# A change to a kernel

A Trainium2 kernel in raw Bass. Each change is traced through the code before it is run; then its result is given, and at the end why.

## The inputs

The reference program's inputs, by name, type and shape:

~~~text
x: float32 [32, 128, 128]
ctx_1024: float32 [32, 128, 128]
mask_BxS2_if1: int32 [32, 128]
mask_BxS2_ik1: int32 [32, 128]
L0_xattn_W0: float32 [128, 128]
L0_xattn_W1: float32 [128, 128]
L0_ffn_router_w: float32 [8, 128]
L0_ffn_w1: float32 [8, 512, 128]
L0_ffn_b1: float32 [8, 512]
L0_ffn_w2: float32 [8, 128, 512]
L0_ffn_b2: float32 [8, 128]
L1_xattn_Wq: float32 [128, 128]
L1_xattn_bq: float32 [128]
L1_xattn_Wk: float32 [128, 128]
L1_xattn_bk: float32 [128]
L1_xattn_Wv: float32 [128, 128]
L1_xattn_bv: float32 [128]
L1_xattn_Wp: float32 [128, 128]
L1_xattn_bp: float32 [128]
L1_ffn_router_w: float32 [8, 128]
L1_ffn_router_b: float32 [8]
L1_ffn_W: float32 [8, 128, 256]
L1_ffn_V: float32 [8, 128, 256]
L1_ffn_W_out: float32 [8, 256, 128]
L2_xattn_ln1_w: float32 [128]
L2_xattn_ln1_b: float32 [128]
L2_xattn_ln2_w: float32 [128]
L2_xattn_ln2_b: float32 [128]
L2_xattn_Wq: float32 [128, 1024]
L2_xattn_Wkv: float32 [128, 2048]
L2_xattn_Wo: float32 [1024, 128]
L2_ffn_gate_w: float32 [128, 8]
L2_ffn_gate_up_w: float32 [8, 128, 512]
L2_ffn_down_w: float32 [8, 256, 128]
L3_xattn_Wq_w: float32 [128, 128]
L3_xattn_Wq_b: float32 [128]
L3_xattn_Wk_w: float32 [128, 128]
L3_xattn_Wk_b: float32 [128]
L3_ffn_gate_w: float32 [128, 8]
L3_ffn_w1: float32 [8, 128, 512]
L3_ffn_b1: float32 [8, 512]
L3_ffn_w2: float32 [8, 512, 128]
L3_ffn_b2: float32 [8, 128]
~~~

## The kernel

This version passes the check below. Parts that the changes do not touch are left out, as marked.

~~~python
from contextlib import ExitStack
import concourse.bass as bass
from concourse import mybir
import numpy as np
ALU = mybir.AluOpType
ACT = mybir.ActivationFunctionType
AX = mybir.AxisListType
F32 = mybir.dt.float32
BF16 = mybir.dt.bfloat16
I32 = mybir.dt.int32
U32 = mybir.dt.uint32
F32R = mybir.dt.float32r
# ... lines 13 to 15 left out
G = 4
# ... lines 17 to 25 left out
SCATTERED = (1, 3,)
# ... lines 27 to 53 left out
        self.counter.value = self.base + turns * len(self.names)
# ... lines 55 to 57 left out
    def link(self, ins=None):
        self.eng.drain()
class Counter:
    def __init__(self, sem):
        self.sem, self.value = sem, 0
# ... lines 63 to 69 left out
        self.PE, self.ACT, self.DVE, self.POOL = (Steps(c, n) for c, n in zip(counters, (pe, act, dve, pool)))
# ... lines 71 to 73 left out
def build(nc, A, out):
    with ExitStack() as top:
# ... lines 76 to 129 left out
        W = 4
# ... lines 131 to 152 left out
        rows_here = counter("rows_here")
        pairs_here = [counter(f"pairs_here{w}") for w in range(W)]
# ... lines 155 to 238 left out
                for c in stream_counters:
                    dve.drain().then_inc(c[2].sem, 1)
                dve.memset(ones[:, :], 1.0)
                dve.memset(braw[:, :], 0.0).then_inc(dve_done.sem, 1)
                dve.wait_ge(mask_words.sem, 16)
                dve.tensor_scalar(mask_b, mask_i, 0.0, MASKED, ALU.is_equal, ALU.mult).then_inc(mask_made.sem, 1)
            @block.tensor
            def _(pe):
                for c in stream_counters:
                    pe.drain().then_inc(c[0].sem, 1)
            @block.scalar
            def _(act):
                for c in stream_counters:
                    act.drain().then_inc(c[1].sem, 1)
                for w in range(W):
                    act.dma_start(group(CT, w), group_rows("ctx_1024", 0, w)).then_inc(ctx_loaded[w].sem, 16)
                act.dma_start(wsmall[:, 0, :], A["L0_xattn_W0"]).then_inc(first_weights.sem, 16)
                act.dma_start(wsmall[:, 1, :], A["L0_xattn_W1"]).then_inc(first_weights.sem, 16)
        dve_done.value, pool_done.value = 1, 4
        for cs in stream_counters:
            for c in cs:
                c.value = 1
        def load_the_rest(sp, bsp, mbf, mraw):
            def load(dst, src, by_element=False, c=loaded):
                sp.dma_start(dst, src, allow_slow_non_contiguous=by_element).then_inc(c.sem, 16)
                c.value += 16
            for w in range(W):
                sp.wait_ge(ctx_loaded[w].sem, 16)
                sp.dma_start(group(CT, W + w), group_rows("ctx_1024", 1, w)).then_inc(ctx_loaded[w].sem, 16)
                sp.wait_ge(x_loaded[w].sem, 16)
                sp.dma_start(group(X, W + w), group_rows("x", 1, w)).then_inc(x_loaded[w].sem, 16)
            for name, width in BIAS_PARTS:
                at = BIAS_AT[name][0] // P
                src = A[name] if len(A[name].shape) == 1 else A[name].rearrange("e f -> (e f)")
                load(braw[:, at:at + width // P], src.rearrange("(p c) -> p c", p=P), c=split_raw)
            load(braw[0:E, NBC - 1:NBC], A["L1_ffn_router_b"].rearrange("(e a) -> e a", a=1), c=split_raw)
            for m, name in enumerate(("mask_BxS2_if1", "mask_BxS2_ik1")):
                load(mraw[:, m, :], A[name].rearrange("b (q c) -> (b q) c", c=B), c=split_raw)
            for i, name in enumerate(("L0_ffn_b1", "L3_ffn_b1")):
                n = E * H1 // P
                load(b1raw[i * n:(i + 1) * n, :], A[name].rearrange("e (c f) -> (e c) f", f=P))
            sp.dma_start(SETB1[:, 0:E * H1].rearrange("p (c h) -> p c h", h=P), A["L0_ffn_w1"].rearrange("e (c p) h -> p (e c) h", p=P)).then_inc(weights_b.sem, 16)
            sp.dma_start(SETB2[:, :].rearrange("p (e f) -> p e f", e=E), A["L0_ffn_w2"].rearrange("e h f -> h e f")).then_inc(weights_b.sem, 16)
            for i, name in enumerate(("L1_xattn_Wq", "L1_xattn_Wk", "L1_xattn_Wv", "L1_xattn_Wp",
                                      "L3_xattn_Wq_w", "L3_xattn_Wk_w")):
                load(wraw[:, i, :], A[name])
            load(router[:, 1, :], A["L1_ffn_router_w"].rearrange("e h -> h e"), True)
            load(router[:, 2, :], A["L2_ffn_gate_w"])
            load(router[:, 3, :], A["L3_ffn_gate_w"])
            for i, name in enumerate(("L3_xattn_Wq_b", "L3_xattn_Wk_b", "L2_xattn_ln1_w", "L2_xattn_ln1_b",
                                      "L2_xattn_ln2_w", "L2_xattn_ln2_b")):
                load(cols[:, i:i + 1], A[name].rearrange("(p a) -> p a", a=1))
            sp.wait_ge(bias_split_made.sem, 3)
            for k in range(3):
                for name, width in BIAS_PARTS + [("router_b", P)]:
                    at = BIAS_AT.get(name, (ROUTER_B_AT,))[0]
                    sp.dma_start(bias_dram[k, at:at + width].rearrange("(p c) -> p c", p=P),
                                 bsp[:, k, at // P:(at + width) // P]).then_inc(bias_stored.sem, 16)
            sp.wait_ge(masks_split_made.sem, 1)
            sp.dma_start(mask_dram[1, :].rearrange("(p c) -> p c", p=P), mbf[:, 1, :]).then_inc(bias_stored.sem, 16)
            bias_stored.value = 16 * (3 * (len(BIAS_PARTS) + 1) + 1)
            sp.wait_ge(bias_stored.sem, bias_stored.value)
            sp.dma_start(rows3[:, :], bias_dram[:, :]).then_inc(rows_loaded.sem, 16)
            sp.wait_ge(loaded.sem, loaded.value)
        rows_loaded.value, weights_b.value = 16, 32
        R_SMALL = 0
        R_ROUTER = R_SMALL + 4 * P
        def seed_scales(ch, dve, rstd, work):
            half, sq = work[:, 0, :], work[:, 1, :]
            bits = work[:, 2, :].bitcast(I32)
            dve.tensor_scalar(half, sq, -0.5, None, ALU.mult)
            ch.link(dve.tensor_scalar(bits, sq.bitcast(I32), 1, None, ALU.logical_shift_right))
            ch.link(dve.tensor_scalar(rstd.bitcast(I32), bits, -1.0, RSQRT_SEED, ALU.mult, ALU.add))
        def refine_scales(ch, dve, rstd, work):
            half, sq = work[:, 0, :], work[:, 1, :]
            ch.link(dve.tensor_tensor(sq, rstd, rstd, ALU.mult))
            ch.link(dve.tensor_tensor(sq, sq, half, ALU.mult))
            ch.link(dve.scalar_tensor_tensor(rstd, sq, 1.5, rstd, ALU.add, ALU.mult))
        def norm_scales(ch, dve, var, rstd, work):
            ch.link(dve.tensor_scalar(work[:, 1, :], var, EPS, None, ALU.add))
# ... lines 319 to 333 stand in the diff
                if free:
                    free(w)
                for j in range(G):
                    n = w * G + j
# ... lines 338 to 350 stand in the diff
                if ctx:
                    ctx_copied[w].value += TURNS
        def combine(dve, ch, g, layer):
            slots = CHOICES[layer]
            for k in range(slots):
                for j in range(G):
                    t = g * G + j
                    xt = flat(X[:, bass.ds(t, 1), :])
                    row = YY[:, bass.ds(t, 1), k, :] if layer in SCATTERED and slots == 2 else (XN, Y1)[k][:, bass.ds(t, 1), :]
                    ins = dve.scalar_tensor_tensor(xt, flat(row), WT[:, k, bass.ds(t, 1)], xt, ALU.mult, ALU.add)
                ch.link(ins)
        def x_tile(g):
            return lambda j: flat(X[:, bass.ds(g * G + j, 1), :])
        def tile_in(t):
            return lambda j: t[:, j, :]
        TAIL = dict(pe=["turn_tail", "logits"], act=["tail_turned", "tail_kept"], dve=["tail_normed", "logits_kept"])
        def norm_tiles(ph):
            return {"stats": sb_in(ph, "norm_stats", [P, W * G, 6]), "mv": sb_in(ph, "mean_var", [P, W * G, 2]),
                    "rstd": sb_in(ph, "rstd", [P, W * G]), "work": sb_in(ph, "newton", [P, 3, W * G])}
        def tail_tiles(ph, rows, turned):
            return {"rows": rows, "turned": turned, "mx": sb_in(ph, "tail_max", [P, G, E]),
                    "ix": sb_in(ph, "tail_index", [P, G, E], U32), "lg": sb_in(ph, "tail_logits", [P, G, E])}
        def tail_norms(dve, ch, i, SS, st, T, free=None):
            norm_all(dve, ch, st, lambda w: x_tile(i * W + w), lambda w: tile_in(T[w]["tl"]["rows"]),
                     lambda w, ins: ins.then_inc(SS[w].dve.sem, SS[w].DVE.tick("tail_normed")), free)
        def tail_dve(dve, ch, g, i, S, tl, logits_bank):
            dve.wait_ge(S.pe.sem, S.PE.at(i, "logits"))
            ch.link(dve.tensor_copy(flat(tl["lg"][:, :, :]), logits_bank[:, 0:G * E]))
            for j in range(G):
                ins = dve.max(tl["mx"][:, j, :], tl["lg"][:, j, :])
            ch.link(ins)
            for j in range(G):
                ins = dve.max_index(tl["ix"][:, j, :], tl["mx"][:, j, :], tl["lg"][:, j, :])
            dve.tensor_copy(flat(group(MX, g)), flat(tl["mx"][:, :, :]))
            dve.tensor_copy(flat(group(LG, g)), flat(tl["lg"][:, :, :]))
            ch.link()
            dve.tensor_copy(flat(group(IX, g)), flat(tl["ix"][:, :, :])).then_inc(S.dve.sem, S.DVE.tick("logits_kept"))
            yield
        def tail_pe(pe, i, S, tl, layer, turn_bank, logits_bank):
            pe.wait_ge(S.dve.sem, S.DVE.at(i, "tail_normed"))
            for j in range(G):
                ins = pe.transpose(turn_bank[:, j * P:(j + 1) * P], tl["rows"][:, j, :], ident[:, :])
            ins.then_inc(S.pe.sem, S.PE.tick("turn_tail"))
            yield
            pe.wait_ge(S.act.sem, S.ACT.at(i, "tail_turned"))
            if layer == 1:
                for j in range(G):
                    pe.matmul(logits_bank[:, j * E:(j + 1) * E], ones[0:3, :], rows3[:, R_ROUTER:R_ROUTER + E],
                              start=(j == 0), stop=False, skip_group_check=True)
            for j in range(G):
                ins = pe.matmul(logits_bank[:, j * E:(j + 1) * E], tl["turned"][:, j, :], router[:, layer, :],
                                start=(layer != 1 and j == 0), stop=True, skip_group_check=True)
            ins.then_inc(S.pe.sem, S.PE.tick("logits"))
            yield
        def tail_act(act, g, i, S, tl, turn_bank):
            act.wait_ge(S.pe.sem, S.PE.at(i, "turn_tail"))
            act.copy(flat(tl["turned"][:, :, :]), turn_bank[:, :]).then_inc(S.act.sem, S.ACT.tick("tail_turned"))
            yield
            act.copy(flat(group(XN, g)), flat(tl["rows"][:, :, :])).then_inc(S.act.sem, S.ACT.tick("tail_kept"))
            yield
        def turn_before(steps, i):
            return i * len(steps.names) + steps.base
        def streams(pe=(), act=(), dve=(), pool=(), tail=True):
            t = TAIL if tail else {}
            return [Stream(c, list(pe) + t.get("pe", []), list(act) + t.get("act", []), list(dve) + t.get("dve", []),
                           list(pool) + t.get("pool", [])) for c in stream_counters]
        def carve(big, at, shape):
            n = int(np.prod(shape[1:]))
            v = big[:, at:at + n]
            return v.rearrange("p (a b) -> p a b", b=shape[2]) if len(shape) == 3 else v
        def turn_group(pe, bank_, src):
            for j in range(G):
                ins = pe.transpose(bank_[:, j * P:(j + 1) * P], src(j), ident[:, :])
            return ins
        def attention_0():
            with ExitStack() as ph:
                SS = streams(pe=["turn_ctx", "keys"] + [f"{n}{h}" for h in range(2) for n in ("turn_u", "scores", "turn_p", "mixed")],
                             act=["ctx_turned", "keys_kept"] + [f"{n}{h}" for h in range(2) for n in ("u_turned", "exp", "p_turned")],
                             dve=["u_normed", "max0", "u_new", "max1"], pool=["x_and_u"])
                T = []
# ... lines 431 to 439 left out
                st = norm_tiles(ph)
# ... lines 441 to 449 left out
                def _(pool):
# ... lines 451 to 462 left out
                    for w in range(W):
                        copy_ctx(w, 0, SS[w], T[w])
# ... lines 465 to 475 left out
                    with pool.Fori(0, TURNS - 1) as i:
                        weave(body(w, i, SS[w], T[w], True) for w in range(W))
                    weave(body(w, TURNS - 1, SS[w], T[w], False) for w in range(W))
                @block.tensor
                def _(pe):
                    def body(w, i, S, t):
                        g, A_, B_ = i * W + w, t["A"], t["B"]
                        pe.wait_ge(S.dve.sem, turn_before(S.DVE, i))
# ... lines 484 to 513 left out
                    with pe.Fori(0, TURNS) as i:
                        weave(body(w, i, SS[w], T[w]) for w in range(W))
                @block.scalar
                def _(act):
# ... lines 518 to 539 left out
                    with act.Fori(0, TURNS) as i:
                        weave(body(w, i, SS[w], T[w]) for w in range(W))
                @block.vector
                def _(dve):
# ... lines 544 to 563 left out
                    with dve.Fori(0, TURNS) as i:
                        norm_all(dve, ch, st, lambda w: x_tile(i * W + w), lambda w: tile_in(T[w]["u"]),
                                 lambda w, ins: ins.then_inc(SS[w].dve.sem, SS[w].DVE.tick("u_normed")),
                                 lambda w: dve.wait_ge(SS[w].act.sem, turn_before(SS[w].ACT, i)),
                                 lambda w: dve.wait_ge(x_loaded[w].sem, i * 16 + 16))
                        weave(body(w, i, SS[w], T[w]) for w in range(W))
                        tail_norms(dve, ch, i, SS, st, T)
                        weave(tail_dve(dve, ch, i * W + w, i, SS[w], T[w]["tl"], T[w]["A"]) for w in range(W))
                close_streams(SS, ctx=True)
# ... lines 573 to 584 left out
        def route(layer, top, capacity):
            n_tiles = {0: TILES_TOP2, 1: TILES_CAP, 2: TILES_TOP2, 3: TILES_TOP1}[layer]
            with ExitStack() as ph:
# ... lines 588 to 636 left out
                def _(dve):
# ... lines 638 to 681 left out
                    if capacity:
                        ch.link(dve.tensor_tensor(posf[:, :, :], posf[:, :, :], keep[:, :, :], ALU.mult))
                        if layer not in SCATTERED:
# ... lines 685 to 687 left out
                    elif layer not in SCATTERED:
# ... lines 689 to 718 left out
                    if layer in SCATTERED:
# ... lines 720 to 761 left out
                def _(pe):
# ... lines 763 to 798 left out
                    def eight(i, s, first):
                        pe.wait_ge(tiles_marked.sem, i + (marked0 + 1))
                        for r in range(EIGHT):
                            own = bank[7][:, 0:n_tiles]
                            ins = pe.matmul(own, hot_row[:, s, :, r], row_at_tile[:, s, :, r], start=first and s == 0 and r == 0, stop=True, skip_group_check=True)
                            if layer in SCATTERED:
# ... lines 805 to 817 left out
        def experts(layer):
# ... lines 819 to 827 left out
            scatters = layer in SCATTERED
            expert_out = tile_scattered if scatters else tile_stored
            with ExitStack() as ph:
# ... lines 831 to 960 left out
                def _(dve):
# ... lines 962 to 992 left out
                    if fixed:
                        ch = Chain(dve)
                        ch.link()
                        for t in range(B):
                            dve.bn_aggr(ctx_mv[:, t, :], ctx_stats[:, t, :])
# ... lines 998 to 1016 left out
        def group_is_here(pool, g, top):
            pool.wait_ge(gathered[g % 2].sem, gathered[g % 2].value + 16 * G * top * (g // 2 + 1))
            pool.sem_inc(rows_here.sem, 1)
        def close_gathers(top):
            for c in gathered:
                c.value += 16 * G * top * NG // 2
            rows_here.value += NG
        def load_pairs(sp, layer):
# ... lines 1025 to 1027 left out
            for i in range(TURNS):
                for w in range(W):
                    if i:
                        sp.wait_ge(pairs_here[w].sem, pairs_here[w].value + 16 * i)
                    at = slice((i * W + w) * G, (i * W + w + 1) * G)
                    sp.dma_start(dst[:, at], src[:, at]).then_inc(pairs_here[w].sem, 16)
        def close_rows(layer):
            if layer in SCATTERED:
                for c in pairs_here:
# ... lines 1037 to 1055 left out
        def combine_and_store(layer):
            with nc.Block() as block:
                if layer in SCATTERED:
# ... lines 1059 to 1066 left out
                def _(dve):
                    ch = Chain(dve)
                    with dve.Fori(0, TURNS) as i:
                        for w in range(W):
                            if layer in SCATTERED:
                                dve.wait_ge(pairs_here[w].sem, i * 16 + (pairs_here[w].value + 16))
                            else:
                                dve.wait_ge(rows_here.sem, i * W + (w + rows_here.value + 1))
                            combine(dve, ch, i * W + w, layer)
# ... lines 1076 to 1083 left out
        def gather_turns(pool, layer, before_turn=None):
            top = CHOICES[layer]
            for g in range(NG + 1):
                if g < NG:
                    if before_turn and g % W == 0:
                        before_turn(g // W)
                    gather_group(pool, g, top)
                if g >= 1:
                    group_is_here(pool, g - 1, top)
        def attention_1(layer_before):
            with ExitStack() as ph:
                VX = P + 16
                SS = streams(pe=["k", "v", "turn_u", "q", "turn_q", "kv", "out", "turn_o", "proj"],
                             act=["v_kept", "k_exp", "u_turned", "q_exp", "q_turned", "o_turned"],
                             dve=["k_less", "k_soft", "u_normed", "q_less", "q_soft", "kv_masked", "o"])
                one = sb_in(ph, "one_column", [P, 1])
                T = []
                for w in range(W):
                    t = {"ctx": carve(SETA1, 2 * w * G * P, [P, G, P]), "v": carve(SETA1, (2 * w + 1) * G * P, [P, G, P]),
                         "k": carve(SETA2, 2 * w * G * P, [P, G * P]), "q": carve(SETA2, (2 * w + 1) * G * P, [P, G * P]),
                         "u": sb_in(ph, "u_rows1", [P, G, P]), "uT": sb_in(ph, "u_turned1", [P, G, P]),
                         "qT": sb_in(ph, "q_turned", [P, G, P]), "kvm": sb_in(ph, "kv_masked", [P, G, VX]),
                         "red": sb_in(ph, "head_sums", [P, 2, G * 16]), "dinv": sb_in(ph, "d_inv", [P, G * 16]),
                         "A": bank[2 * w], "B": bank[2 * w + 1]}
                    t["tl"] = tail_tiles(ph, t["u"], t["uT"])
                    T.append(t)
                st = norm_tiles(ph)
                block = ph.enter_context(nc.Block())
                @block.gpsimd
                def _(pool):
                    def copy_ctx(i):
                        for w in range(W):
                            if i:
                                pool.wait_ge(SS[w].pe.sem, SS[w].PE.at(i - 1, "v"))
                            pool.tensor_copy(flat(T[w]["ctx"]), flat(group(CTT, i * W + w))).then_inc(ctx_copied[w].sem, 1)
                    if layer_before in SCATTERED:
                        for i in range(TURNS):
                            copy_ctx(i)
                    else:
                        gather_turns(pool, layer_before, copy_ctx)
                @block.sync
                def _(sp):
                    if layer_before in SCATTERED:
                        load_pairs(sp, layer_before)
                    sp.wait_ge(SS[W - 1].dve.sem, SS[W - 1].DVE.at(TURNS - 1, "u_normed"))
                    sp.dma_start(head_raw[:, 0:INNER], A["L2_xattn_Wq"]).then_inc(weights_x.sem, 16)
                    sp.dma_start(head_raw[:, INNER:3 * INNER], A["L2_xattn_Wkv"]).then_inc(weights_x.sem, 16)
                    sp.dma_start(head_o.rearrange("p (c d) -> p c d", d=P), A["L2_xattn_Wo"].rearrange("(c p) d -> p c d", p=P)).then_inc(weights_x.sem, 16)
                @block.vector
                def _(dve):
                    ch = Chain(dve)
                    def heads(ap):
                        return ap.rearrange("p (h c) -> p h c", c=8)
                    def wide(ap):
                        return ap.unsqueeze(2).to_broadcast([P, G * 16, 8])
                    def soft_heads(i, S, t, src, name, at):
                        dst, red = t[name], t["red"]
                        dve.wait_ge(S.pe.sem, S.PE.at(i, name))
                        ch.link(dve.tensor_reduce(red[:, at, :], heads(src), AX.X, ALU.max))
                        dve.tensor_tensor(heads(dst), heads(src), wide(red[:, at, :]), ALU.subtract).then_inc(S.dve.sem, S.DVE.tick(f"{name}_less"))
                        yield
                        dve.wait_ge(S.act.sem, S.ACT.at(i, f"{name}_exp"))
                        ch.link(dve.tensor_reduce(red[:, at + 1, :], heads(dst), AX.X, ALU.add))
                        ch.link(dve.reciprocal(red[:, at + 1, :], red[:, at + 1, :]))
                        dve.tensor_tensor(heads(dst), heads(dst), wide(red[:, at + 1, :]), ALU.mult).then_inc(S.dve.sem, S.DVE.tick(f"{name}_soft"))
                        yield
                    def body(w, i, S, t):
                        g, A_, B_ = i * W + w, t["A"], t["B"]
                        yield from soft_heads(i, S, t, A_[:, :], "q", 0)
                        dve.wait_ge(S.pe.sem, S.PE.at(i, "kv"))
                        dve.tensor_tensor(t["kvm"][:, :, 0:P], A_[:, :].rearrange("p (j c) -> p j c", c=P), blocks[:, 0:P].unsqueeze(1).to_broadcast([P, G, P]), ALU.mult)
                        dve.tensor_tensor(t["kvm"][:, :, P:VX], B_[:, 0:G].unsqueeze(2).to_broadcast([P, G, 16]),
                                          blocks[:, P:VX].unsqueeze(1).to_broadcast([P, G, 16]), ALU.mult).then_inc(S.dve.sem, S.DVE.tick("kv_masked"))
                        yield
                        dve.wait_ge(S.pe.sem, S.PE.at(i, "out"))
                        ch.link(dve.reciprocal(t["dinv"][:, :], B_[:, 0:G * 16]))
                        o = flat(t["u"][:, :, :])
                        ch.link(dve.tensor_tensor(heads(o), heads(A_[:, :]), wide(t["dinv"][:, :]), ALU.mult))
                        dve.tensor_tensor(o, o, t["q"], ALU.add).then_inc(S.dve.sem, S.DVE.tick("o"))
                        yield
                        dve.wait_ge(S.pe.sem, S.PE.at(i, "proj"))
                        dve.tensor_tensor(flat(group(X, g)), flat(group(X, g)), A_[:, :], ALU.add)
                        yield
# ... lines 1167 to 1176 stand in the diff
                        weave(tail_dve(dve, ch, i * W + w, i, SS[w], T[w]["tl"], T[w]["A"]) for w in range(W))
                @block.scalar
                def _(act):
                    def body(w, i, S, t):
                        g, A_, B_ = i * W + w, t["A"], t["B"]
                        def keep(step, name, dst):
                            act.wait_ge(S.pe.sem, S.PE.at(i, step))
                            act.copy(flat(t[dst][:, :, :]), B_[:, :]).then_inc(S.act.sem, S.ACT.tick(name))
                        def exp(name):
                            act.wait_ge(S.dve.sem, S.DVE.at(i, f"{name}_less"))
                            act.activation(t[name], t[name], ACT.Exp).then_inc(S.act.sem, S.ACT.tick(f"{name}_exp"))
                        keep("v", "v_kept", "v")
                        yield
                        exp("k")
                        yield
                        keep("turn_u", "u_turned", "uT")
                        yield
                        exp("q")
                        yield
                        keep("turn_q", "q_turned", "qT")
                        yield
                        keep("turn_o", "o_turned", "uT")
                        yield
                        yield from tail_act(act, g, i, S, t["tl"], B_)
                    with act.Fori(0, TURNS) as i:
                        weave(body(w, i, SS[w], T[w]) for w in range(W))
                @block.tensor
                def _(pe):
                    def biased(out_, which, lhs, w):
                        for j in range(G):
                            pe.matmul(out_[:, j * P:(j + 1) * P], ones[0:3, :], rows3[:, R_SMALL + which * P:R_SMALL + (which + 1) * P],
                                      start=(j == 0), stop=False, skip_group_check=True)
                        for j in range(G):
                            ins = pe.matmul(out_[:, j * P:(j + 1) * P], lhs[:, j, :], w, start=False, stop=True, skip_group_check=True)
                        return ins
                    def body(w, i, S, t):
                        g, A_, B_ = i * W + w, t["A"], t["B"]
                        pe.wait_ge(S.dve.sem, turn_before(S.DVE, i))
                        pe.wait_ge(ctx_copied[w].sem, i + (ctx_copied[w].value + 1))
                        biased(A_, 1, t["ctx"], wsmall[:, 3, :]).then_inc(S.pe.sem, S.PE.tick("k"))
                        biased(B_, 2, t["ctx"], wsmall[:, 4, :]).then_inc(S.pe.sem, S.PE.tick("v"))
                        yield
                        pe.wait_ge(S.act.sem, S.ACT.at(i, "v_kept"))
                        pe.wait_ge(S.dve.sem, S.DVE.at(i, "u_normed"))
                        turn_group(pe, B_, tile_in(t["u"])).then_inc(S.pe.sem, S.PE.tick("turn_u"))
                        yield
                        pe.wait_ge(S.act.sem, S.ACT.at(i, "u_turned"))
                        biased(A_, 0, t["uT"], wsmall[:, 2, :]).then_inc(S.pe.sem, S.PE.tick("q"))
                        yield
                        pe.wait_ge(S.dve.sem, S.DVE.at(i, "q_soft"))
                        turn_group(pe, B_, lambda j: t["q"][:, j * P:(j + 1) * P]).then_inc(S.pe.sem, S.PE.tick("turn_q"))
                        for j in range(G):
                            pe.matmul(A_[:, j * P:(j + 1) * P], t["k"][:, j * P:(j + 1) * P], t["v"][:, j, :], start=True, stop=True)
                        yield
                        pe.wait_ge(S.act.sem, S.ACT.at(i, "q_turned"))
                        for j in range(G):
                            ins = pe.matmul(B_[:, j:j + 1], t["k"][:, j * P:(j + 1) * P], one[:, :], start=True, stop=True)
                        ins.then_inc(S.pe.sem, S.PE.tick("kv"))
                        yield
                        pe.wait_ge(S.dve.sem, S.DVE.at(i, "kv_masked"))
                        for j in range(G):
                            pe.matmul(A_[:, j * P:(j + 1) * P], t["qT"][:, j, :], t["kvm"][:, j, 0:P], start=True, stop=True)
                            ins = pe.matmul(B_[:, j * 16:(j + 1) * 16], t["qT"][:, j, :], t["kvm"][:, j, P:VX], start=True, stop=True)
                        ins.then_inc(S.pe.sem, S.PE.tick("out"))
                        yield
                        pe.wait_ge(S.dve.sem, S.DVE.at(i, "o"))
                        turn_group(pe, B_, tile_in(t["u"])).then_inc(S.pe.sem, S.PE.tick("turn_o"))
                        yield
                        pe.wait_ge(S.act.sem, S.ACT.at(i, "o_turned"))
                        biased(A_, 3, t["uT"], wsmall[:, 5, :]).then_inc(S.pe.sem, S.PE.tick("proj"))
                        yield
                        yield from tail_pe(pe, i, S, t["tl"], 1, B_, A_)
                    pe.wait_ge(rows_loaded.sem, rows_loaded.value)
                    with pe.Fori(0, TURNS) as i:
                        weave(body(w, i, SS[w], T[w]) for w in range(W))
                close_streams(SS, ctx=True)
                close_rows(layer_before)
        KVT = SETB[:, 0:B * 2 * P].rearrange("p (b k) -> p b k", k=2 * P)
        def attention_2(layer_before):
            assert layer_before in SCATTERED
            with ExitStack() as ph:
# ... lines 1258 to 1272 left out
                row_stats_, row_mv, row_rstd, row_work = (sb_in(ph, f"rows2_{n}", sh) for n, sh in (("stats", [P, 2, G, 6]), ("mv", [P, 2 * G, 2]), ("rstd", [P, 2 * G]), ("work", [P, 3, 2 * G])))
# ... lines 1274 to 1539 left out
                def aggregate(dve, ch, halves):
                    for half in halves:
                        for j in range(G):
                            dve.bn_aggr(row_mv[:, half * G + j, :], row_stats_[:, half, j, :])
# ... lines 1544 to 1669 left out
        def attention_3(layer_before):
            SCALE = float(P) ** -0.5
            with ExitStack() as ph:
                SS = streams(pe=["k", "turn_u", "q", "scores", "turn_p", "mixed"],
# ... lines 1674 to 1683 left out
                st = norm_tiles(ph)
                mask_here = masks_loaded.value + 16
                block = ph.enter_context(nc.Block())
                @block.sync
                def _(sp):
                    sp.dma_start(mask[:, :], mask_dram[1:2, :]).then_inc(masks_loaded.sem, 16)
                    if layer_before in SCATTERED:
                        load_pairs(sp, layer_before)
                if layer_before not in SCATTERED:
                    @block.gpsimd
                    def _(pool):
                        gather_turns(pool, layer_before)
                @block.tensor
                def _(pe):
                    def body(w, i, S, t):
                        g, A_, B_ = i * W + w, t["A"], t["B"]
                        pe.wait_ge(S.dve.sem, turn_before(S.DVE, i))
                        pe.matmul(A_[:, :], wsmall[:, 7, :], flat(group(CTT, g)), start=True, stop=True).then_inc(S.pe.sem, S.PE.tick("k"))
                        yield
                        pe.wait_ge(S.dve.sem, S.DVE.at(i, "u_normed"))
                        turn_group(pe, B_, tile_in(t["u"])).then_inc(S.pe.sem, S.PE.tick("turn_u"))
                        yield
                        pe.wait_ge(S.act.sem, S.ACT.at(i, "u_turned"))
                        pe.matmul(B_[:, :], wsmall[:, 6, :], flat(t["uT"][:, :, :]), start=True, stop=True).then_inc(S.pe.sem, S.PE.tick("q"))
                        pe.matmul(A_[:, :], ones[0:1, :], mask[:, bass.ds(g * (G * P), G * P)], start=True, stop=False, skip_group_check=True)
                        yield
                        pe.wait_ge(S.act.sem, S.ACT.at(i, "q_kept"))
                        for j in range(G):
                            ins = pe.matmul(A_[:, j * P:(j + 1) * P], t["qT"][:, j, :], t["kT"][:, j, :], start=False, stop=True, skip_group_check=True)
                        ins.then_inc(S.pe.sem, S.PE.tick("scores"))
                        yield
                        pe.wait_ge(S.act.sem, S.ACT.at(i, "exp"))
                        turn_group(pe, B_, tile_in(t["probs"])).then_inc(S.pe.sem, S.PE.tick("turn_p"))
                        yield
                        pe.wait_ge(S.act.sem, S.ACT.at(i, "p_turned"))
                        for j in range(G):
                            ins = pe.matmul(A_[:, j * P:(j + 1) * P], t["probsT"][:, j, :], flat(CT[:, bass.ds(g * G + j, 1), :]), start=True, stop=True)
                        ins.then_inc(S.pe.sem, S.PE.tick("mixed"))
                        yield
                        yield from tail_pe(pe, i, S, t["tl"], 3, B_, A_)
                    pe.wait_ge(masks_loaded.sem, mask_here)
                    with pe.Fori(0, TURNS) as i:
                        weave(body(w, i, SS[w], T[w]) for w in range(W))
                @block.scalar
                def _(act):
                    def body(w, i, S, t):
                        g, A_, B_ = i * W + w, t["A"], t["B"]
                        act.wait_ge(S.pe.sem, S.PE.at(i, "k"))
                        act.activation(flat(t["kT"]), A_[:, :], ACT.Identity, bias=cols[:, 1:2]).then_inc(S.act.sem, S.ACT.tick("k_kept"))
                        yield
                        act.wait_ge(S.pe.sem, S.PE.at(i, "turn_u"))
                        act.copy(flat(t["uT"][:, :, :]), B_[:, :]).then_inc(S.act.sem, S.ACT.tick("u_turned"))
                        yield
                        act.wait_ge(S.pe.sem, S.PE.at(i, "q"))
                        act.activation(flat(t["qT"]), B_[:, :], ACT.Identity, bias=cols[:, 0:1]).then_inc(S.act.sem, S.ACT.tick("q_kept"))
                        yield
                        act.wait_ge(S.dve.sem, S.DVE.at(i, "max"))
                        for j in range(G):
                            ins = act.activation(t["probs"][:, j, :], A_[:, j * P:(j + 1) * P], ACT.Exp, bias=t["nmax"][:, j:j + 1], scale=SCALE, accum_out=t["sums"][:, j:j + 1])
                        ins.then_inc(S.act.sem, S.ACT.tick("exp"))
                        yield
                        act.wait_ge(S.pe.sem, S.PE.at(i, "turn_p"))
                        act.copy(flat(t["probsT"]), B_[:, :]).then_inc(S.act.sem, S.ACT.tick("p_turned"))
                        yield
                        yield from tail_act(act, g, i, S, t["tl"], B_)
                    with act.Fori(0, TURNS) as i:
                        weave(body(w, i, SS[w], T[w]) for w in range(W))
                @block.vector
                def _(dve):
                    ch = Chain(dve)
                    def body(w, i, S, t):
                        g, A_ = i * W + w, t["A"]
                        dve.wait_ge(S.pe.sem, S.PE.at(i, "scores"))
                        ch.link(dve.tensor_reduce(t["nmax"][:, :], A_[:, :].rearrange("p (j l) -> p j l", j=G), AX.X, ALU.max, negate=True))
                        dve.tensor_scalar(t["nmax"][:, :], t["nmax"][:, :], SCALE, None, ALU.mult).then_inc(S.dve.sem, S.DVE.tick("max"))
                        yield
                        dve.wait_ge(S.act.sem, S.ACT.at(i, "exp"))
                        ch.link(dve.reciprocal(t["rinv"][:, :], t["sums"][:, :]))
                        yield
                        dve.wait_ge(S.pe.sem, S.PE.at(i, "mixed"))
                        for j in range(G):
                            xt = x_tile(g)(j)
# ... lines 1766 to 1775 stand in the diff
                        weave(tail_dve(dve, ch, i * W + w, i, SS[w], T[w]["tl"], T[w]["A"]) for w in range(W))
                close_streams(SS)
                close_rows(layer_before)
        route(0, 2, 0)
        experts(0)
        attention_1(0)
        route(1, 2, CAPACITY)
        experts(1)
        attention_2(1)
        route(2, 2, 0)
        experts(2)
        attention_3(2)
        route(3, 1, 0)
        experts(3)
        combine_and_store(3)
_INS = ['x', 'ctx_1024', 'mask_BxS2_if1', 'mask_BxS2_ik1', 'L0_xattn_W0', 'L0_xattn_W1', 'L0_ffn_router_w', 'L0_ffn_w1', 'L0_ffn_b1', 'L0_ffn_w2', 'L0_ffn_b2', 'L1_xattn_Wq', 'L1_xattn_bq', 'L1_xattn_Wk', 'L1_xattn_bk', 'L1_xattn_Wv', 'L1_xattn_bv', 'L1_xattn_Wp', 'L1_xattn_bp', 'L1_ffn_router_w', 'L1_ffn_router_b', 'L1_ffn_W', 'L1_ffn_V', 'L1_ffn_W_out', 'L2_xattn_ln1_w', 'L2_xattn_ln1_b', 'L2_xattn_ln2_w', 'L2_xattn_ln2_b', 'L2_xattn_Wq', 'L2_xattn_Wkv', 'L2_xattn_Wo', 'L2_ffn_gate_w', 'L2_ffn_gate_up_w', 'L2_ffn_down_w', 'L3_xattn_Wq_w', 'L3_xattn_Wq_b', 'L3_xattn_Wk_w', 'L3_xattn_Wk_b', 'L3_ffn_gate_w', 'L3_ffn_w1', 'L3_ffn_b1', 'L3_ffn_w2', 'L3_ffn_b2']
def kernel(**inputs):
    import numpy as _np
    import concourse.bacc as _bacc
    from concourse import mybir as _mybir
    from concourse.bass_utils import run_bass_kernel_spmd as _run
    nc = _bacc.Bacc("TRN2", target_bir_lowering=False, num_devices=1)
    arrays, handles = {}, {}
    for name in _INS:
        a = _np.ascontiguousarray(inputs[name])
        arrays[f"in_{name}_dram"] = a
        handles[name] = nc.dram_tensor(f"in_{name}_dram", a.shape, _mybir.dt.from_np(a.dtype), kind="ExternalInput").ap()
    out = nc.dram_tensor("out_0_dram", (B, P, P), _mybir.dt.float32, kind="ExternalOutput").ap()
    build(nc, handles, out)
    r = _run(nc, [arrays], core_ids=[0])
    return r.results[0]["out_0_dram"]
~~~

## The check

Each version is built for the chip and then run in the instruction-level simulator with its race detector on. The run must end, and the outputs must be finite and agree with the reference within bounds. A version can fail by a data race, a semaphore race, a deadlock, NaN or inf, wrong values, a read of memory that it has not written, or a refusal by the build. The simulator fills memory that was never written with NaN and refuses most reads of bytes that still belong to an earlier tile.

## Change 1, to the kernel above

~~~diff
--- before.py
+++ after.py
@@ -319,15 +319,19 @@
             seed_scales(ch, dve, rstd, work)
             for _ in range(3):
                 refine_scales(ch, dve, rstd, work)
+        def aggregate_stream(dve, st, w):
+            for j in range(w * G, (w + 1) * G):
+                dve.bn_aggr(st["mv"][:, j, :], st["stats"][:, j, :])
         def norm_all(dve, ch, st, src, dst, signal, free=None, here=None):
             for w in range(W):
                 if here:
                     here(w)
                 for j in range(G):
                     dve.bn_stats(st["stats"][:, w * G + j, :], src(w)(j))
+                if w:
+                    aggregate_stream(dve, st, w - 1)
             ch.link()
-            for j in range(W * G):
-                dve.bn_aggr(st["mv"][:, j, :], st["stats"][:, j, :])
+            aggregate_stream(dve, st, W - 1)
             ch.link()
             norm_scales(ch, dve, st["mv"][:, :, 1], st["rstd"][:, :], st["work"])
             for w in range(W):
@@ -338,13 +342,12 @@
                     ins = dve.tensor_scalar(dst(w)(j), src(w)(j), st["mv"][:, n, 0:1], st["rstd"][:, n:n + 1],
                                             ALU.subtract, ALU.mult)
                 signal(w, ins)
-        def combine_turn(dve, ch, i, layer):
-            for w in range(W):
-                if layer in SCATTERED:
-                    dve.wait_ge(pairs_here[w].sem, i * 16 + (pairs_here[w].value + 16))
-                else:
-                    dve.wait_ge(rows_here.sem, i * W + (w + rows_here.value + 1))
-                combine(dve, ch, i * W + w, layer)
+        def combine_stream(dve, ch, i, w, layer):
+            if layer in SCATTERED:
+                dve.wait_ge(pairs_here[w].sem, i * 16 + (pairs_here[w].value + 16))
+            else:
+                dve.wait_ge(rows_here.sem, i * W + (w + rows_here.value + 1))
+            combine(dve, ch, i * W + w, layer)
         def close_streams(SS, ctx=False):
             for w, S in enumerate(SS):
                 S.close(TURNS)
@@ -1167,10 +1170,10 @@
                     dve.memset(one[:, :], 1.0)
                     with dve.Fori(0, TURNS) as i:
                         weave(soft_heads(i, SS[w], T[w], T[w]["A"][:, :], "k", 0) for w in range(W))
-                        combine_turn(dve, ch, i, layer_before)
                         norm_all(dve, ch, st, lambda w: x_tile(i * W + w), lambda w: tile_in(T[w]["u"]),
                                  lambda w, ins: ins.then_inc(SS[w].dve.sem, SS[w].DVE.tick("u_normed")),
-                                 lambda w: dve.wait_ge(SS[w].act.sem, turn_before(SS[w].ACT, i)))
+                                 lambda w: dve.wait_ge(SS[w].act.sem, turn_before(SS[w].ACT, i)),
+                                 lambda w: combine_stream(dve, ch, i, w, layer_before))
                         weave(body(w, i, SS[w], T[w]) for w in range(W))
                         ch.link()
                         tail_norms(dve, ch, i, SS, st, T)
@@ -1766,10 +1769,10 @@
                             dve.scalar_tensor_tensor(xt, A_[:, j * P:(j + 1) * P], t["rinv"][:, j:j + 1], xt, ALU.mult, ALU.add)
                         yield
                     with dve.Fori(0, TURNS) as i:
-                        combine_turn(dve, ch, i, layer_before)
                         norm_all(dve, ch, st, lambda w: x_tile(i * W + w), lambda w: tile_in(T[w]["u"]),
                                  lambda w, ins: ins.then_inc(SS[w].dve.sem, SS[w].DVE.tick("u_normed")),
-                                 lambda w: dve.wait_ge(SS[w].act.sem, turn_before(SS[w].ACT, i)))
+                                 lambda w: dve.wait_ge(SS[w].act.sem, turn_before(SS[w].ACT, i)),
+                                 lambda w: combine_stream(dve, ch, i, w, layer_before))
                         weave(body(w, i, SS[w], T[w]) for w in range(W))
                         ch.link()
                         tail_norms(dve, ch, i, SS, st, T)
~~~

### Trace

1. Hunks in order.
   - Hunk 1: a new `aggregate_stream(dve, st, w)` issues four `bn_aggr`, reading `stats[:, 4w..4w+3, :]` and writing `mv[:, 4w..4w+3, :]`. In `norm_all` it is called for stream w-1 after the `bn_stats` of stream w; the last stream is aggregated after the `ch.link()`.
   - Hunk 2: `combine_turn` becomes `combine_stream` for one w, with the same waits on `pairs_here[w]` or `rows_here`.
   - Hunk 3 (`attention_1`): the combine moves into the `here` argument of `norm_all`.
   - Hunk 4 (`attention_3`): the same move.
   - No tile, bank, shape or semaphore is added.

2. Indices of `aggregate_stream`. With W=4 and G=4, the loop calls w-1 = 0, 1, 2 and covers columns 0-3, 4-7 and 8-11. The final call `aggregate_stream(dve, st, W - 1)` covers 12-15. All 16 `mv` rows are written once, as `range(W * G)` did. The operands are the same SBUF slices as before, one column at a time, so legality and space do not change. The name `aggregate` in `attention_2` is a different local function on `row_mv`.

3. Arguments of the moved combine. The signature is `norm_all(dve, ch, st, src, dst, signal, free=None, here=None)`. In both calls the ACT wait is seventh and therefore `free`, and the combine lambda is eighth and therefore `here`. The lambda parameter w is the stream, and i is the Fori variable, used in the turn in which it is bound.

4. Semaphore targets of the combine. In `attention_1(0)`, layer 0 is not in `SCATTERED = (1, 3,)`, so the wait is `i * W + (w + rows_here.value + 1)`. For turn 0 the offsets are 1, 2, 3, 4; for turn 1 they are 5 to 8, and each later turn adds 4. `group_is_here` adds one per group in order, so group i*4+w is present at that count. `attention_3(2)` is the same, since 2 is not in SCATTERED either. The waits come in the same order as before, so the counts hold.

5. Can the move deadlock? Before, the DVE met all four row waits before any `bn_stats`; now it meets them in the same order, with only statistics between. The pool gathers of turn i can be held by `copy_ctx(i)` waiting for the PE's "v" of turn i-1, whose instruction precedes `u_normed` on the PE. The DVE still signals `u_normed` only after all four combines, so no new wait precedes any increment the pool needs. The cycle is absent.

6. Does the combine reach X before the statistics read it? `combine` writes `xt` for four tiles and ends each k with `ch.link(ins)`, where `link` is `self.eng.drain()`. Two slots mean two drains. The `bn_stats` of the same stream come after the second drain. They then read settled tiles.

7. The main question: what stands between `bn_stats` writing `stats` and `bn_aggr` reading it? Previously one `ch.link()` stood after all 16 `bn_stats`. Take `attention_1`, w=1: `bn_stats` 0-3, then `here(1)` with its combine and two drains, then `bn_stats` 4-7, then `bn_aggr` 0-3. The drains inside combine stand between writer and reader. For w=2 and w=3 the same holds, and stream 3 has the explicit link. This call, and its twin in `attention_3`, close.

8. Now the call in `attention_0`. Its `here` is `lambda w: dve.wait_ge(x_loaded[w].sem, i * 16 + 16)`. This waits for a DMA's increment; it is no drain and says nothing of the DVE's own writes. Issue order on the DVE:
   - w=0: wait x_loaded[0], `bn_stats` 0, 1, 2, 3; `if w` is false.
   - w=1: wait x_loaded[1], `bn_stats` 4-7, then `bn_aggr` 0-3 reading `stats` 0-3.
   - w=2: wait, `bn_stats` 8-11, `bn_aggr` 4-7.
   - w=3: wait, `bn_stats` 12-15, `bn_aggr` 8-11.
   - then `ch.link()`, `bn_aggr` 12-15, `ch.link()`.
   For streams 0 to 2 no `link` and no DVE semaphore lies between the write of `stats` and its read.

9. Does queue order close it? The Trainium skill's VectorE page says the pipeline flush after an op does not make a same-engine read-after-write safe, and that a semaphore is needed. It also reports that one intervening DVE op removed the stale read in the measured case. Here `bn_stats` 3 and `bn_aggr` 3 have seven instructions between them (`bn_stats` 4-7, `bn_aggr` 0-2). On silicon a stale value is therefore unlikely, but that is distance, not an ordering that a detector can derive.

10. Does the kernel itself ever lean on distance? In `combine`, the k=1 update of tile j=0 follows the k=0 update with three other ops between, and a `link` is still issued. In `tail_dve`, the copy of `ix` follows two unrelated copies and again has `ch.link()`. Every printed dependent DVE pair checked here has a drain or a semaphore round trip through another engine. In-order completion is relied on only through a later instruction's increment, as in `kvm`, which is a waited semaphore. The printed lines thus give no instance of an undrained read-after-write.

11. The third kind of call, `tail_norms`, passes no `here` at all. Sequence: `bn_stats` 0-3, 4-7, `bn_aggr` 0-3, and so on, again with no drain before the final link. It runs in `attention_0`, `attention_1` and `attention_3`. The `ch.link()` that precedes `tail_norms` orders X, not these statistics.

12. Remaining hazards. `mv` written early by `bn_aggr` 0-11 is read only after the second `ch.link()`, by `norm_scales` and the normalising ops, so it closes. Rewriting `stats` in the next call comes after the drains of `norm_scales`. Both are ordered.

13. Weighing. The moved combine is sound, and its drains cover the two head calls in `attention_1` and `attention_3`. The early aggregation in `attention_0` and in all tail norms reads `stats` that an undrained DVE op wrote, on every turn and first in turn 0 of `attention_0`. The values would probably be right, so wrong numbers rank below. The forecast is a data race on `norm_stats`; the doubt is whether the detector counts same-engine pairs that lie several instructions apart.

Verdict before the run: it fails with a data race (chance of passing: 30 in 100).

### Result

The version failed with a data race.

~~~text
RaceCondition: Single-core race (core 0)
READ(norm_stats) without proper synchronization with prior op WRITE(norm_stats) which is DVE instruction #4, but this READ is only synchronized with DVE instructions through #3.
Prior Instruction I-905 : DVE BNStats out=[dt.float32@norm_stats_set:[[96, 128], [1, 6]]] in=[dt.float32@x_rows_set:R[DVE_tmp_914][[4096, 128], [1, 128]]] 
Current Instruction I-982 : DVE BNStatsAggregate out=[dt.float32@mean_var_set:[[32, 128], [1, 2]]] in=[dt.float32@norm_stats_set:[[96, 128], [1, 6]]] 
~~~

## Trying a fix

Step 8 found this fault: the reader I-982 (`BNStatsAggregate` on `norm_stats`) is ordered only through DVE #3, while the writer I-905 (`BNStats`) is #4. One `ch.link()` before the early `aggregate_stream` in `norm_all` supplies the missing drain and also cures the tail calls of step 11.

~~~diff
--- before.py
+++ after.py
@@ -330,4 +330,5 @@
                     dve.bn_stats(st["stats"][:, w * G + j, :], src(w)(j))
                 if w:
+                    ch.link()
                     aggregate_stream(dve, st, w - 1)
             ch.link()
~~~

Each early `bn_aggr` now follows a drain issued after its stream's `bn_stats`, in head and tail calls alike, and the last stream keeps its own link. The same drain puts earlier readers of `mv` before its early rewrite. It allocates nothing and changes no count, and a drain waits on no other engine. The remaining doubt is a second race from the moved combine, which its own drains should exclude. Chance of passing: 91 in 100.

The patched version passed the check.

The run confirms that a `ch.link()` before each early `aggregate_stream` cures the fault in this check; the patched version was not run on a chip. No run tested the tail calls alone. The early aggregation stays, but each drain also waits for the `bn_stats` of stream w. In `attention_1` and `attention_3` each head call gets three drains (for w = 1, 2 and 3) more than it needs, since `combine` already drains.

## Why change 1 failed

The run's message sets the rule: a DVE read needs order after the DVE write, and program order does not count. Before the change one `ch.link()` followed all 16 `bn_stats`. The Trainium skill's VectorE page calls a same-engine read-after-write unsafe, yet one intervening op removed the stale reads it measured; with at least seven here, likely only the checker objects. `bn_stats` into `bn_aggr` on a chip is not run.

The trace in hindsight. Step 8 decided it: it noticed that the `here` of `attention_0` is no drain and wrote out the undrained order. Its count holds, as does step 9's "seven instructions between" (four `bn_stats` plus three `bn_aggr`).

Step 11 goes beyond the printed lines in "The `ch.link()` that precedes `tail_norms`" where it includes `attention_0`: no `ch.link()` is printed there between `weave(body(...))` and `tail_norms`; only `attention_1` and `attention_3` print one, and the `body` of `attention_0`, which could hold one, is left out.

Steps 6 and 7 take two slots, though `CHOICES` is left out; `route(0, 2, 0)` and `route(2, 2, 0)` support it.

The result settles step 13's doubt: distance on the same engine does not satisfy the detector. The tail norms of step 11 have the same slip by the code, but the first message stops at one pair and shows nothing of them; in the patched version they get the same drain through `norm_all`.

To carry over. When a reduction over DVE results is moved up ahead of the drain that served all of them, check every caller for a drain or a DVE semaphore between each write and its read; a callback that drains in one caller may only wait for a DMA in another.
